# A change to a kernel

A Trainium2 kernel in raw Bass. Each change is traced through the code before it is run; then its result is given, and at the end why.

## The inputs

From the reference program:

~~~python
kernel_name = 'mk_seq_preln_d1_jaxref_r8_3541b8'
~~~

The reference program's inputs, by name, type and shape:

~~~text
L0_attn_x: float32 [16, 256, 128]
L0_attn_Wk: float32 [128, 128]
L0_attn_Wv: float32 [128, 128]
L0_attn_Wq: float32 [128, 128]
L0_attn_Wout: float32 [128, 128]
L0_attn_W0: float32 [128, 128]
L0_attn_W1: float32 [128, 128]
L0_attn_Wg_decay: float32 [1, 128]
L0_attn_bg_decay: float32 [1]
L0_attn_Wg_lr: float32 [1, 128]
L0_attn_bg_lr: float32 [1]
L0_attn_Wg_mom: float32 [1, 128]
L0_attn_bg_mom: float32 [1]
L0_ffn_Wr: float32 [128, 8]
L0_ffn_W1: float32 [8, 128, 512]
L0_ffn_W2: float32 [8, 512, 128]
~~~

## The kernel

This version passes the check below. Parts that the changes do not touch are left out, as marked.

~~~python
from contextlib import ExitStack
import numpy as np
import concourse.bass as bass
from concourse import mybir
ALU = mybir.AluOpType
ACT = mybir.ActivationFunctionType
F32 = mybir.dt.float32
BF16 = mybir.dt.bfloat16
I32 = mybir.dt.int32
U32 = mybir.dt.uint32
AX = mybir.AxisListType.X
P = 128
EPS = 1e-5
ERR_CLIP = 5.0
GRAD_CLIP = 1.0
SCALE = 2.0 / 512.0
CAP_FACTOR = 1.25
GROUP = 4
WK, WKT, WVT, WQ, W0T, W1N, W1T, WOT = range(8)
def build(nc: bass.Bass, x: bass.AP, wpack: bass.AP, wsmall: bass.AP, biases: bass.AP,
          w_up: bass.AP, w_down: bass.AP, out: bass.AP):
    T, D = x.shape
    E, _, F = w_up.shape
    assert D == P
    TILES = T // P
    NB = TILES // GROUP
    COLS = GROUP * P
    CAP = int(CAP_FACTOR * T / E)
    ST = CAP // P
    HALF = CAP // 2
    FC = F // P
    assert NB == 8 and E == 8 and CAP == ST * P and HALF <= 512 and FC == 4
    C_MEAN, C_VAR, C_D, C_ID = D, D + 1, D + 2, D + 2 + E
    ROW = C_ID + 1
    NO_SLOT = float(2 ** 20)
    NO_TOKEN = float(T)
    disp = nc.dram_tensor("disp", [E * CAP, ROW], F32, kind="Internal").ap()
    with ExitStack() as ctx:
        def sb(name, shape, dt=F32):
            return ctx.enter_context(nc.sbuf_tensor(name, shape, dt))
        def sem(name):
            return ctx.enter_context(nc.semaphore(name))
        bank = [ctx.enter_context(nc.psum_tensor(f"bank{i}", [P, 512], F32)) for i in range(8)]
        ident = sb("ident", [P, P])
        centre = sb("centre", [P, P])
# ... lines 46 to 58 left out
        xr = sb("xr", [P, TILES * P])
# ... lines 60 to 70 left out
        ds = sb("ds", [P, 2, COLS])
# ... lines 72 to 89 left out
        rows = sb("rows", [P, TILES, ROW])
# ... lines 91 to 102 left out
        rs2 = sb("rs2", [P, TILES])
        rs2p = sb("rs2p", [P, TILES])
        nmr2 = sb("nmr2", [P, TILES])
        empty = sb("empty", [P, ST, ROW])
        dr = sb("dr", [P, E, ST, ROW])
        ids = sb("ids", [P, 2, ST], I32)
        ve3 = sb("ve3", [P, ST])
        rs3 = sb("rs3", [P, 2, ST])
        tn = sb("tn", [P, CAP])
        tt = sb("tt", [P, CAP])
        dd = sb("dd", [P, ST, E])
        th = sb("th", [P, ST, E])
        den = sb("den", [P, ST, E])
        rat = sb("rat", [P, ST, E])
        esum = sb("esum", [P, ST])
        pm = sb("pm", [P, ST])
        w1r = sb("w1r", [P, 2, F])
        w2r = sb("w2r", [P, 2, FC, P])
        ht = sb("ht", [P, FC, CAP])
        orow = sb("orow", [P, 2, ST, P])
        warm = sb("warm", [P, 2])
        spare = sb("spare", [P, 5])
        def w(k):
            return wts[:, k * P:(k + 1) * P]
        def tile(t, g):
            return t[:, g * P:(g + 1) * P]
        names = """wts_loaded small_loaded ident_ready consts_ready zeros_ready dve_consts empty_ready disp_init
            mv_stat mv_ready veps_ready rstd_ready xn_ready xt_done xnt_ready copied pre_done sig_ready a1_ready
            at_done a1t_ready err_done clip_ready et_done ert_ready dw_done ds1_ready ds_ready d1_ready g1_done
            gt_done setup_mm setup_ready gates_mm gate_step gates_ready upd_step gt_ready g0_mm w0_ready w1_ready
            mz_mm mz_ready n2_ready z_done silu_ready o_done x1_ready x1t_done x1t_ready lg_done
            mx_ready d_ready cand_ready best_ready hot_ready count_ready pos_mm own_ready pos_ready slot_ready
            over_ready idx_ready stat2_done mv2_ready scattered ve2_ready rs2_ready nm_ready base_ready base_ready_v
            rows_ids ve3_ready rs3_ready tn_ready tt_mm tt_ready h_mm h_ready y_mm
            dd_ready th_ready den_ready rat_ready esum_ready pm_ready fin_ready warmed""".split()
        S = {n: sem(n) for n in names}
        x_loaded = [sem(f"x_loaded{i}") for i in range(2)]
        base_stored = [sem(f"base_stored{i}") for i in range(2)]
        dr_loaded = [sem(f"dr_loaded{i}") for i in range(2)]
        w1_loaded = [sem(f"w1_loaded{i}") for i in range(2)]
        w2_loaded = [sem(f"w2_loaded{i}") for i in range(2)]
        sent = [sem(f"sent{i}") for i in range(2)]
        def wait(eng, s, count):
            if isinstance(count, int) and count <= 0:
                return
            eng.wait_ge(S[s] if isinstance(s, str) else s, count)
        block = ctx.enter_context(nc.Block())
        @block.sync
        def _(sp):
            def load_x(i, c):
                if isinstance(i, int) and c < 2:
                    pass
                else:
                    sp.wait_ge(x_loaded[c % 2], 16 * (i + c // 2))
                b = 2 * i + c
                sp.dma_start(xr[:, bass.ds(COLS * b, COLS)].rearrange("p (g d) -> p g d", d=P),
                             x_view[:, bass.ds(GROUP * b, GROUP), :]).then_inc(x_loaded[c % 2], 16)
            x_view = x.rearrange("(n p) d -> p n d", p=P)
            out_view = out.rearrange("(n p) d -> p n d", p=P)
            load_x(0, 0)
            sp.dma_start(wts[:], wpack).then_inc(S["wts_loaded"], 16)
            load_x(0, 1)
            sp.dma_start(gw[:], wsmall).then_inc(S["small_loaded"], 16)
            sp.dma_start(gate_b[:], biases.to_broadcast([P, 3])).then_inc(S["small_loaded"], 16)
            with sp.Fori(0, NB // 2 - 1) as i:
                load_x(i, 2)
                load_x(i, 3)
            sp.wait_ge(S["empty_ready"], 2)
            with sp.Fori(0, E) as e:
                sp.dma_start(disp[bass.ds(CAP * e, CAP), :].rearrange("(p s) c -> p s c", s=ST),
                             empty[:]).then_inc(S["disp_init"], 16)
            def load_weights(i, c):
                e = 2 * i + c
                wait(sp, "h_mm", 2 * FC * (e - 1))
                sp.dma_start(w1r[:, c % 2, :], w_up[bass.ds(e, 1)].rearrange("e d f -> d (e f)")
                             ).then_inc(w1_loaded[c % 2], 16)
                wait(sp, "y_mm", e - 1)
                sp.dma_start(w2r[:, c % 2], w_down[bass.ds(e, 1)].rearrange("e (c p) d -> p (e c) d", p=P)
                             ).then_inc(w2_loaded[c % 2], 16)
            def load_rows(i, c):
                if not (isinstance(i, int) and c < 2):
                    sp.wait_ge(dr_loaded[c % 2], 16 * (i + c // 2))
                e = 2 * i + c
                sp.dma_start(dr[:, bass.ds(e, 1)].rearrange("p e s c -> p (e s c)"),
                             disp[bass.ds(CAP * e, CAP), :].rearrange("(p s) c -> p (s c)", s=ST)
                             ).then_inc(dr_loaded[c % 2], 16)
            load_weights(0, 0)
            load_weights(0, 1)
            sp.wait_ge(S["scattered"], 16 * TILES)
            load_rows(0, 0)
            load_rows(0, 1)
            with sp.Fori(0, E // 2 - 1) as i:
                load_rows(i, 2)
                load_rows(i, 3)
            def store_base(k0, n, made, count):
                sp.wait_ge(S[made], count)
                sp.dma_start(out_view[:, k0:k0 + n, :],
                             xr[:, k0 * P:(k0 + n) * P].rearrange("p (g d) -> p g d", d=P)
                             ).then_inc(base_stored[made == "base_ready"], 16)
            BT = TILES // 4
            store_base(0, BT, "base_ready", 1)
            store_base(2 * BT, 2 * BT, "base_ready_v", 1)
            store_base(BT, BT, "base_ready", 2)
            load_weights(0, 2)
            load_weights(0, 3)
            with sp.Fori(1, E // 2 - 1) as i:
                load_weights(i, 2)
                load_weights(i, 3)
            sp.wait_ge(base_stored[0], 16)
            sp.wait_ge(base_stored[1], 32)
            sp.wait_ge(sent[0], 16 * ST * E // 2)
            sp.wait_ge(sent[1], 16 * ST * E // 2)
        @block.gpsimd
        def _(pool):
            g = nc.gpsimd
            def carry(k):
                g.tensor_tensor(spare[:, k:k + 1], eps[:, 0:1], eps[:, 0:1], ALU.add)
            g.memset(ident[:], 0.0).then_inc(S["ident_ready"], 1)
# ... lines 221 to 245 left out
            def keep_xnt(i, c):
                b = 2 * i + c
                pool.wait_ge(S["xnt_ready"], b + 1)
                g.tensor_copy(xnt_all[:, bass.ds(COLS * b, COLS)], xnt[:]).then_inc(S["copied"], 1)
# ... lines 250 to 284 left out
            def base_scales(h):
                n = TILES // 2
                k = slice(n * h, n * (h + 1))
                wait(pool, "rs2_ready", h)
                g.tensor_tensor(veps[:], rows[:, k, C_VAR], eps[:], ALU.add).then_inc(S["ve2_ready"], 1)
                pool.wait_ge(S["ve2_ready"], h + 1)
                g.tensor_tensor(rs2[:, k], veps[:], neg_half[:], ALU.pow).then_inc(S["rs2_ready"], 1)
            def rstd_rows(i, c):
                e = 2 * i + c
                pool.wait_ge(dr_loaded[c % 2], 16 * (i + c // 2 + 1))
                wait(pool, "rs3_ready", e)
                g.tensor_tensor(ve3[:], dr[:, bass.ds(e, 1), :, C_VAR].rearrange("p e s -> p (e s)"), eps[:, 0:ST], ALU.add).then_inc(S["ve3_ready"], 1)
                pool.wait_ge(S["ve3_ready"], e + 1)
                wait(pool, "dd_ready", e - 1)
                wait(pool, "tn_ready", e - 1)
                g.tensor_tensor(rs3[:, c % 2, :], ve3[:], neg_half[:, 0:ST], ALU.pow).then_inc(S["rs3_ready"], 1)
            def send(i, c):
                e = 2 * i + c
                pool.wait_ge(S["fin_ready"], e + 1)
                carry(c % 2 if c < 2 else 3 + c % 2)
                for s in range(ST):
                    g.indirect_dma_start(
                        out, bass.IndirectOffsetOnAxis(ap=ids[:, c % 2, s:s + 1].bitcast(U32), axis=0),
                        orow[:, c % 2, s, :], None, bounds_check=T - 1, oob_is_err=False
                    ).then_inc(sent[c % 2], 16)
            base_scales(0)
            rstd_rows(0, 0)
            base_scales(1)
            rstd_rows(0, 1)
            rstd_rows(0, 2)
            pool.wait_ge(base_stored[0], 16)
            pool.wait_ge(base_stored[1], 32)
            send(0, 0)
            rstd_rows(0, 3)
            send(0, 1)
            with pool.Fori(1, E // 2 - 1) as i:
                for c in (0, 1):
                    rstd_rows(i, c + 2)
                    send(i, c)
            send(0, E - 2)
            send(0, E - 1)
        @block.scalar
        def _(act):
            a = nc.scalar
            def turn_xn(i, c):
                b = 2 * i + c
                act.wait_ge(S["xt_done"], b + 1)
                wait(act, "err_done", b)
                wait(act, "copied", b)
                a.activation(xnt[:], bank[0][:], ACT.Copy, accum_out=xsum[:, bass.ds(b, 1)]
                             ).then_inc(S["xnt_ready"], 1)
            def sigmoid(i, c):
                b = 2 * i + c
                act.wait_ge(S["pre_done"], b + 1)
                wait(act, "ds_ready", b - 1)
                a.activation(sg[:, c % 2], bank[1][:], ACT.Sigmoid).then_inc(S["sig_ready"], 1)
            def turn_a1(i, c):
                b = 2 * i + c
                act.wait_ge(S["at_done"], b + 1)
                wait(act, "err_done", b)
                a.activation(a1t[:], bank[2][:], ACT.Copy).then_inc(S["a1t_ready"], 1)
            def turn_err(i, c):
                b = 2 * i + c
                act.wait_ge(S["et_done"], b + 1)
                wait(act, "dw_done", b)
                a.activation(ert[:], bank[4][:], ACT.Copy).then_inc(S["ert_ready"], 1)
# ... lines 351 to 369 left out
            def silu(i, c):
                b = 2 * i + c
                act.wait_ge(S["z_done"], b + 1)
                wait(act, "o_done", b)
                a.activation(st[:], bank[0][:], ACT.Silu).then_inc(S["silu_ready"], 1)
            def turn_x1(i, c):
                b = 2 * i + c
                act.wait_ge(S["x1t_done"], b + 1)
                wait(act, "lg_done", b)
                a.activation(x1t[:], bank[2][:], ACT.Copy).then_inc(S["x1t_ready"], 1)
            def base_rows(h):
                act.wait_ge(S["nm_ready"], 3)
                for k in range(TILES // 4 * h, TILES // 4 * (h + 1)):
                    ins = a.activation(tile(xr, k), rows[:, k, 0:D], ACT.Identity, bias=nmr2[:, k:k + 1],
                                       scale=rs2p[:, k:k + 1])
                ins.then_inc(S["base_ready"], 1)
            silu(0, 0)
            silu(0, 1)
# ... lines 388 to 390 left out
                    silu(i, c + 2)
            turn_x1(0, NB - 2)
            turn_x1(0, NB - 1)
            def turn_t(i, c):
                e = 2 * i + c
                act.wait_ge(S["tt_mm"], e + 1)
                wait(act, "h_mm", 2 * FC * e)
                a.activation(tt[:, 0:4 * P], bank[6][:], ACT.Copy)
                a.activation(tt[:, 4 * P:], bank[7][:, 0:P], ACT.Copy).then_inc(S["tt_ready"], 1)
            def relu(i, c):
                e = 2 * i + c
                for k in range(2 * FC):
                    half, f = divmod(k, FC)
                    act.wait_ge(S["h_mm"], 2 * FC * e + k + 1)
                    if k == 0:
                        wait(act, "y_mm", e)
                    a.activation(ht[:, f, half * HALF:(half + 1) * HALF], bank[k % 4][:, 0:HALF], ACT.Relu
                                 ).then_inc(S["h_ready"], 1)
            def tanh(i, c):
                e = 2 * i + c
                act.wait_ge(S["dd_ready"], e + 1)
                wait(act, "rat_ready", e)
                a.activation(th[:], dd[:], ACT.Tanh, scale=0.5).then_inc(S["th_ready"], 1)
            base_rows(0)
            turn_t(0, 0)
            tanh(0, 0)
            relu(0, 0)
            base_rows(1)
            turn_t(0, 1)
            tanh(0, 1)
            relu(0, 1)
# ... lines 422 to 433 left out
        def _(dve):
            v = nc.vector
            def carry():
                v.memset(spare[:, 2:3], 0.0)
# ... lines 438 to 459 left out
            def make_a1(i, c):
                b = 2 * i + c
                dve.wait_ge(S["sig_ready"], b + 1)
                wait(dve, "g1_done", b - 1)
                wait(dve, "ds_ready", b - 1)
                v.tensor_tensor(a1[:, c % 2], bank[1][:], sg[:, c % 2], ALU.mult).then_inc(S["a1_ready"], 1)
            def make_d1(i, c):
                b = 2 * i + c
                dve.wait_ge(S["dw_done"], b + 1)
                dve.wait_ge(S["ds_ready"], b + 1)
                wait(dve, "gt_done", b)
                v.tensor_tensor(d1[:], bank[5][:], ds[:, c % 2], ALU.mult).then_inc(S["d1_ready"], 1)
            def clip_err(i, c):
                b = 2 * i + c
                dve.wait_ge(S["err_done"], b + 1)
                wait(dve, "g1_done", b)
                v.tensor_scalar(er[:], bank[3][:], ERR_CLIP, -ERR_CLIP, ALU.min, ALU.max
                                ).then_inc(S["clip_ready"], 1)
# ... lines 478 to 525 left out
            LIMIT = GRAD_CLIP / SCALE
# ... lines 527 to 546 left out
            def router(i, c):
                b = 2 * i + c
                lg = bank[3][:, 0:GROUP * E].rearrange("p (g e) -> p g e", e=E)
                ps = bank[4][:, 0:GROUP * E].rearrange("p (g e) -> p g e", e=E)
                d = rows[:, bass.ds(GROUP * b, GROUP), C_D:C_D + E]
                def wide(t):
                    return t[:].rearrange("p (g o) -> p g o", o=1).to_broadcast([P, GROUP, E])
                def s0():
                    dve.wait_ge(S["lg_done"], b + 1)
                    v.reduce_max(mx[:], lg, AX).then_inc(S["mx_ready"], 1)
                def s1():
                    dve.wait_ge(S["mx_ready"], b + 1)
                    v.tensor_tensor(d, lg, wide(mx), ALU.subtract).then_inc(S["d_ready"], 1)
                def s2():
                    dve.wait_ge(S["d_ready"], b + 1)
                    v.scalar_tensor_tensor(
                        out=cand[:], in0=d, scalar=0.0,
                        in1=rank[:].rearrange("p (o e) -> p o e", o=1).to_broadcast([P, GROUP, E]),
                        op0=ALU.is_ge, op1=ALU.mult).then_inc(S["cand_ready"], 1)
                def s3():
                    dve.wait_ge(S["cand_ready"], b + 1)
                    v.reduce_max(best[:], cand[:], AX).then_inc(S["best_ready"], 1)
                def s4():
                    dve.wait_ge(S["best_ready"], b + 1)
                    v.tensor_tensor(hot[:, c % 2, 1:, :], cand[:], wide(best), ALU.is_equal
                                    ).then_inc(S["hot_ready"], 1)
                def s5():
                    dve.wait_ge(S["hot_ready"], b + 1)
                    with nc.allow_low_precision("counts up to 32 are exact in bfloat16"):
                        v.reduce_sum(hot[:, 1 - c % 2, 0, :], hot[:, c % 2].rearrange("p g e -> p e g"), AX
                                     ).then_inc(S["count_ready"], 1)
                def s6():
                    dve.wait_ge(S["pos_mm"], b + 1)
                    v.tensor_tensor(own[:], ps, hot[:, c % 2, 1:, :], ALU.mult).then_inc(S["own_ready"], 1)
                def s7():
                    dve.wait_ge(S["own_ready"], b + 1)
                    v.reduce_sum(pos[:], own[:], AX).then_inc(S["pos_ready"], 1)
                def s8():
                    dve.wait_ge(S["pos_ready"], b + 1)
                    v.scalar_tensor_tensor(out=slot[:], in0=best[:], scalar=-float(CAP), in1=pos[:],
                                           op0=ALU.mult, op1=ALU.add).then_inc(S["slot_ready"], 1)
                    v.tensor_scalar(over[:], pos[:], float(CAP), NO_SLOT, ALU.is_ge, ALU.mult
                                    ).then_inc(S["over_ready"], 1)
                def s9():
                    dve.wait_ge(S["over_ready"], b + 1)
                    v.scalar_tensor_tensor(out=idx[:, bass.ds(GROUP * b, GROUP)], in0=slot[:],
                                           scalar=float(E * CAP), in1=over[:], op0=ALU.add, op1=ALU.add
                                           ).then_inc(S["idx_ready"], 1)
                return [s0, s1, s2, s3, s4, s5, s6, s7, s8, s9]
# ... lines 596 to 598 left out
                    def step():
                        if k == 0:
                            dve.wait_ge(S["x1_ready"], b + 1)
                            wait(dve, "mv2_ready", 2 * b)
                            carry()
                        ins = v.bn_stats(stat2[:, k, :], rows[:, bass.ds(GROUP * b + k, 1), 0:D
                                                              ].rearrange("p a d -> p (a d)"))
                        if k == GROUP - 1:
                            ins.then_inc(S["stat2_done"], 1)
                    return step
                def aggr(k):
                    def step():
                        if k == 0:
                            dve.wait_ge(S["stat2_done"], b + 1)
                            carry()
                        ins = v.bn_aggr(mv2[:, k, :], stat2[:, k, :])
                        if k == GROUP - 1:
                            ins.then_inc(S["mv2_ready"], 1)
                    return step
                def put():
                    dve.wait_ge(S["mv2_ready"], 2 * b + 1)
                    v.tensor_copy(rows[:, bass.ds(GROUP * b, GROUP), C_MEAN:C_VAR + 1], mv2[:]
                                  ).then_inc(S["mv2_ready"], 1)
                return [one(k) for k in range(GROUP)], [aggr(k) for k in range(GROUP)] + [put]
            def second(i, c, last=False):
                r = router(i, c - 1)
                s, g = stats2(i, c)
                for step in (r[0], s[0], r[1], s[1], r[2], s[2], r[3], s[3], r[4], g[0], r[5], g[1], r[6], g[2],
                             r[7], g[3], r[8], g[4], r[9]):
                    step()
                if not last:
                    add_x(i, c + 1)
# ... lines 631 to 639 left out
            second(0, NB - 1, last=True)
            for step in router(0, NB - 1):
                step()
            def base_rows():
                for h in range(2):
                    k = slice(TILES // 2 * h, TILES // 2 * (h + 1))
                    dve.wait_ge(S["rs2_ready"], h + 1)
                    v.tensor_scalar(rs2p[:, k], rs2[:, k], 1.0, None, ALU.add).then_inc(S["nm_ready"], 1)
                    v.scalar_tensor_tensor(out=nmr2[:, k], in0=rs2[:, k], scalar=-1.0, in1=rows[:, k, C_MEAN],
                                           op0=ALU.mult, op1=ALU.mult).then_inc(S["nm_ready"], 2)
                    if h == 0:
                        norm_rows(0, 0)
                        scaled(0, 0)
                dve.wait_ge(S["nm_ready"], 6)
                for k in range(TILES // 2, TILES):
                    ins = v.tensor_scalar(tile(xr, k), rows[:, k, 0:D], rs2p[:, k:k + 1], nmr2[:, k:k + 1],
                                          ALU.mult, ALU.add)
                ins.then_inc(S["base_ready_v"], 1)
            def of(e, part):
                return dr[:, bass.ds(e, 1), :, part].rearrange("p e s c -> p (e s) c")
            def norm_rows(i, c):
                e = 2 * i + c
                dve.wait_ge(S["rs3_ready"], e + 1)
                wait(dve, "tt_mm", e)
                row = of(e, slice(0, ROW))
                for s in range(ST):
                    ins = v.tensor_scalar(tn[:, s * P:(s + 1) * P], row[:, s, 0:D], row[:, s, C_MEAN:C_MEAN + 1],
                                          rs3[:, c % 2, s:s + 1], ALU.subtract, ALU.mult)
                ins.then_inc(S["tn_ready"], 1)
            def scaled(i, c):
                e = 2 * i + c
                wait(dve, "th_ready", e)
                v.tensor_tensor(dd[:], of(e, slice(C_D, C_D + E)),
                                rs3[:, c % 2].rearrange("p (s o) -> p s o", o=1).to_broadcast([P, ST, E]),
                                ALU.mult).then_inc(S["dd_ready"], 1)
            def pmax(i, c):
                e = 2 * i + c
                dve.wait_ge(S["th_ready"], e + 1)
                v.tensor_scalar(den[:], th[:], -1.0, 1.0, ALU.mult, ALU.add).then_inc(S["den_ready"], 1)
                dve.wait_ge(S["den_ready"], e + 1)
                v.reciprocal(rat[:], den[:]).then_inc(S["rat_ready"], 1)
                dve.wait_ge(S["rat_ready"], e + 1)
                v.scalar_tensor_tensor(out=den[:], in0=th[:], scalar=1.0, in1=rat[:], op0=ALU.add,
                                       op1=ALU.mult).then_inc(S["esum_ready"], 1)
                dve.wait_ge(S["esum_ready"], 2 * e + 1)
                v.reduce_sum(esum[:], den[:], AX).then_inc(S["esum_ready"], 1)
                dve.wait_ge(S["esum_ready"], 2 * e + 2)
                v.reciprocal(pm[:], esum[:]).then_inc(S["pm_ready"], 1)
            def finish(i, c, first):
                e = 2 * i + c
                if not first:
                    dve.wait_ge(sent[c % 2], 16 * ST * (i + c // 2))
                v.tensor_copy(ids[:, c % 2].rearrange("p (s o) -> p s o", o=1),
                              of(e, slice(C_ID, C_ID + 1)).bitcast(I32))
                dve.wait_ge(S["y_mm"], e + 1)
                dve.wait_ge(S["pm_ready"], e + 1)
                row = of(e, slice(0, ROW))
                for s in range(ST):
                    y = bank[4][:, s * P:(s + 1) * P] if s < 4 else bank[5][:, 0:P]
                    ins = v.scalar_tensor_tensor(out=orow[:, c % 2, s, :], in0=y, scalar=pm[:, s:s + 1],
                                                 in1=row[:, s, 0:D], op0=ALU.mult, op1=ALU.add)
                ins.then_inc(S["fin_ready"], 1)
            def expert(i, c, first=False, last=False):
                if not last:
                    norm_rows(i, c + 1)
                pmax(i, c)
                if not last:
                    scaled(i, c + 1)
                finish(i, c, first)
            base_rows()
            expert(0, 0, first=True)
            expert(0, 1, first=True)
            with dve.Fori(0, E // 2 - 2) as i:
# ... lines 713 to 717 left out
        def _(pe):
            t = nc.tensor
            def turn(dst, src, n=GROUP):
                for k in range(n):
                    ins = t.transpose(tile(dst, k), tile(src, k), ident[:])
                return ins
            def turn_xn(i, c):
                b = 2 * i + c
                pe.wait_ge(S["xn_ready"], b + 1)
                wait(pe, "xnt_ready", b)
                turn(bank[0], xn[:, c % 2]).then_inc(S["xt_done"], 1)
# ... lines 729 to 735 left out
            def turn_a1(i, c):
                b = 2 * i + c
                pe.wait_ge(S["a1_ready"], b + 1)
                wait(pe, "a1t_ready", b)
                turn(bank[2], a1[:, c % 2]).then_inc(S["at_done"], 1)
# ... lines 741 to 748 left out
            def turn_err(i, c):
                b = 2 * i + c
                pe.wait_ge(S["clip_ready"], b + 1)
                wait(pe, "ert_ready", b)
                turn(bank[4], er).then_inc(S["et_done"], 1)
# ... lines 754 to 760 left out
            def grad1(i, c):
                for k in range(GROUP):
                    ins = t.matmul(bank[6][:, 0:P], tile(er, k), tile(a1[:, c % 2], k), start=False, stop=False,
                                   skip_group_check=True)
                ins.then_inc(S["g1_done"], 1)
# ... lines 766 to 818 left out
            def hidden(i, c):
                b = 2 * i + c
                wait(pe, "silu_ready", b)
                t.matmul(bank[0][:], mz[:], xnt_all[:, bass.ds(COLS * b, COLS)], start=True, stop=True
                         ).then_inc(S["z_done"], 1)
# ... lines 824 to 830 left out
            def turn_x1(i, c):
                b = 2 * i + c
                pe.wait_ge(S["x1_ready"], b + 1)
                wait(pe, "x1t_ready", b)
                for k in range(GROUP):
                    ins = t.transpose(tile(bank[2], k), x1_tile(i, c, k), ident[:])
                ins.then_inc(S["x1t_done"], 1)
            def x1_tile(i, c, k):
                return rows[:, GROUP * (2 * i + c) + k, 0:D]
# ... lines 840 to 846 left out
            def positions(i, c):
                b = 2 * i + c
                pe.wait_ge(S["hot_ready"], b + 1)
                wait(pe, "count_ready", b)
                wait(pe, "own_ready", b)
                ps = bank[4][:, 0:GROUP * E]
                h = hot[:, c % 2]
                t.matmul(ps, upper[:], h[:, 1:, :].rearrange("p g e -> p (g e)"), start=True, stop=False)
                for k in range(GROUP):
                    n = GROUP - k
                    ins = t.matmul(ps[:, k * E:].rearrange("p (g e) -> p g e", e=E), ones[:],
                                   h[:, k:k + 1, :].to_broadcast([P, n, E]), start=False,
                                   stop=(k == GROUP - 1))
                ins.then_inc(S["pos_mm"], 1)
# ... lines 861 to 873 left out
                if b + 2 < NB:
                    hidden(0, b + 2)
            positions(0, NB - 1)
            def turn_t(i, c):
                e = 2 * i + c
                pe.wait_ge(S["tn_ready"], e + 1)
                wait(pe, "tt_ready", e)
                for s in range(ST):
                    o = tile(bank[6], s) if s < 4 else bank[7][:, 0:P]
                    ins = t.transpose(o, tile(tn, s), ident[:])
                ins.then_inc(S["tt_mm"], 1)
            def layer1(i, c):
                e = 2 * i + c
                pe.wait_ge(S["tt_ready"], e + 1)
                pe.wait_ge(w1_loaded[c % 2], 16 * (i + c // 2 + 1))
                for k in range(2 * FC):
                    half, f = divmod(k, FC)
                    if k >= 4:
                        pe.wait_ge(S["h_ready"], 2 * FC * e + k - 3)
                    t.matmul(bank[k % 4][:, 0:HALF], w1r[:, c % 2, f * P:(f + 1) * P],
                             tt[:, half * HALF:(half + 1) * HALF], start=True, stop=True
                             ).then_inc(S["h_mm"], 1)
            def layer2(i, c):
                e = 2 * i + c
                pe.wait_ge(S["h_ready"], 2 * FC * (e + 1))
                pe.wait_ge(w2_loaded[c % 2], 16 * (i + c // 2 + 1))
                wait(pe, "fin_ready", e)
                for s in range(ST):
                    y = tile(bank[4], s) if s < 4 else bank[5][:, 0:P]
                    for f in range(FC):
                        ins = t.matmul(y, ht[:, f, s * P:(s + 1) * P], w2r[:, c % 2, f, :],
                                       start=(f == 0), stop=(f == FC - 1))
                ins.then_inc(S["y_mm"], 1)
            turn_t(0, 0)
            with pe.Fori(0, E // 2 - 1) as i:
                for c in (0, 1):
                    layer1(i, c)
                    turn_t(i, c + 1)
                    layer2(i, c)
            layer1(0, E - 2)
            turn_t(0, E - 1)
            layer2(0, E - 2)
            layer1(0, E - 1)
            layer2(0, E - 1)
def kernel(**inputs):
    import concourse.bacc as bacc
    from concourse.bass_utils import run_bass_kernel_spmd
    a = {k.removeprefix("L0_"): np.asarray(v) for k, v in inputs.items()}
    x = a["attn_x"]
    Wk, Wv, Wq, Wout, W0, W1 = (a["attn_" + n] for n in ("Wk", "Wv", "Wq", "Wout", "W0", "W1"))
    arrays = {
        "x": np.ascontiguousarray(x.reshape(-1, x.shape[-1])),
        "wpack": np.ascontiguousarray(np.concatenate([Wk, Wk.T, Wv.T, Wq, W0.T, W1, W1.T, Wout.T], axis=1)),
        "wsmall": np.ascontiguousarray(np.concatenate(
            [a["attn_Wg_decay"].T, a["attn_Wg_lr"].T, a["attn_Wg_mom"].T, a["ffn_Wr"]], axis=1)),
        "biases": np.concatenate([a["attn_bg_decay"], a["attn_bg_lr"], a["attn_bg_mom"]])[None, :],
        "w_up": np.ascontiguousarray(a["ffn_W1"]),
        "w_down": np.ascontiguousarray(a["ffn_W2"]),
    }
    nc = bacc.Bacc("TRN2", target_bir_lowering=False, num_devices=1)
    args = [nc.dram_tensor(f"in_{n}", v.shape, mybir.dt.from_np(v.dtype), kind="ExternalInput").ap()
            for n, v in arrays.items()]
    y = nc.dram_tensor("out_y", arrays["x"].shape, F32, kind="ExternalOutput").ap()
    build(nc, *args, y)
    r = run_bass_kernel_spmd(nc, [{f"in_{n}": v for n, v in arrays.items()}], core_ids=[0])
    return r.results[0]["out_y"].reshape(x.shape)
~~~

## The check

Each version is built for the chip and then run in the instruction-level simulator with its race detector on. The run must end, and the outputs must be finite and agree with the reference within bounds. A version can fail by a data race, a semaphore race, a deadlock, NaN or inf, wrong values, a read of memory that it has not written, or a refusal by the build. The simulator fills memory that was never written with NaN and refuses most reads of bytes that still belong to an earlier tile.

## Change 1, to the kernel above

~~~diff
--- before.py
+++ after.py
@@ -6,6 +6,7 @@
 ACT = mybir.ActivationFunctionType
 F32 = mybir.dt.float32
 BF16 = mybir.dt.bfloat16
+F32R = mybir.dt.float32r
 I32 = mybir.dt.int32
 U32 = mybir.dt.uint32
 AX = mybir.AxisListType.X
@@ -29,6 +30,7 @@
     ST = CAP // P
     HALF = CAP // 2
     FC = F // P
+    BT = TILES // 4
     assert NB == 8 and E == 8 and CAP == ST * P and HALF <= 512 and FC == 4
     C_MEAN, C_VAR, C_D, C_ID = D, D + 1, D + 2, D + 2 + E
     ROW = C_ID + 1
@@ -105,25 +107,33 @@
         nmr2 = sb("nmr2", [P, TILES])
         empty = sb("empty", [P, ST, ROW])
         dr = sb("dr", [P, E, ST, ROW])
+        w1_in = dr[:].rearrange("p e s c -> p (e s c)")[:, 0:E * F]
         ids = sb("ids", [P, 2, ST], I32)
         ve3 = sb("ve3", [P, ST])
         rs3 = sb("rs3", [P, 2, ST])
-        tn = sb("tn", [P, CAP])
-        tt = sb("tt", [P, CAP])
+        tt_hi = sb("tt_hi", [P, CAP])
+        tt_lo = sb("tt_lo", [P, CAP])
         dd = sb("dd", [P, ST, E])
         th = sb("th", [P, ST, E])
         den = sb("den", [P, ST, E])
         rat = sb("rat", [P, ST, E])
         esum = sb("esum", [P, ST])
         pm = sb("pm", [P, ST])
-        w1r = sb("w1r", [P, 2, F])
-        w2r = sb("w2r", [P, 2, FC, P])
+        yscale = sb("yscale", [P, ST])
+        w1_hi = sb("w1_hi", [P, E, F])
+        w1_lo = sb("w1_lo", [P, E, F])
+        w2 = sb("w2", [P, E, FC, P])
         ht = sb("ht", [P, FC, CAP])
         orow = sb("orow", [P, 2, ST, P])
         warm = sb("warm", [P, 2])
         spare = sb("spare", [P, 5])
         def w(k):
             return wts[:, k * P:(k + 1) * P]
+        def y_tile(s):
+            o = bank[(4, 5, 3)[s // 2]][:, s % 2 * P:(s % 2 + 1) * P]
+            return o, min(s | 1, ST - 1)
+        def f32r(ap):
+            return ap.bitcast(F32R)
         def tile(t, g):
             return t[:, g * P:(g + 1) * P]
         names = """wts_loaded small_loaded ident_ready consts_ready zeros_ready dve_consts empty_ready disp_init
@@ -133,14 +143,12 @@
             mz_mm mz_ready n2_ready z_done silu_ready o_done x1_ready x1t_done x1t_ready lg_done
             mx_ready d_ready cand_ready best_ready hot_ready count_ready pos_mm own_ready pos_ready slot_ready
             over_ready idx_ready stat2_done mv2_ready scattered ve2_ready rs2_ready nm_ready base_ready base_ready_v
-            rows_ids ve3_ready rs3_ready tn_ready tt_mm tt_ready h_mm h_ready y_mm
+            rows_ids ve3_ready rs3_ready w_up_loaded w_down_loaded centred hi_ready lo_ready tt_mm tt_hi_ready
+            tt_lo_ready h_mm h_ready y_mm base_stored yscale_ready
             dd_ready th_ready den_ready rat_ready esum_ready pm_ready fin_ready warmed""".split()
         S = {n: sem(n) for n in names}
         x_loaded = [sem(f"x_loaded{i}") for i in range(2)]
-        base_stored = [sem(f"base_stored{i}") for i in range(2)]
         dr_loaded = [sem(f"dr_loaded{i}") for i in range(2)]
-        w1_loaded = [sem(f"w1_loaded{i}") for i in range(2)]
-        w2_loaded = [sem(f"w2_loaded{i}") for i in range(2)]
         sent = [sem(f"sent{i}") for i in range(2)]
         def wait(eng, s, count):
             if isinstance(count, int) and count <= 0:
@@ -167,18 +175,12 @@
             with sp.Fori(0, NB // 2 - 1) as i:
                 load_x(i, 2)
                 load_x(i, 3)
+            sp.dma_start(w1_in.rearrange("p (e f) -> p e f", f=F), w_up.rearrange("e d f -> d e f")).then_inc(S["w_up_loaded"], 16)
+            sp.dma_start(w2[:], w_down.rearrange("e (c p) d -> p e c d", p=P)).then_inc(S["w_down_loaded"], 16)
             sp.wait_ge(S["empty_ready"], 2)
             with sp.Fori(0, E) as e:
                 sp.dma_start(disp[bass.ds(CAP * e, CAP), :].rearrange("(p s) c -> p s c", s=ST),
                              empty[:]).then_inc(S["disp_init"], 16)
-            def load_weights(i, c):
-                e = 2 * i + c
-                wait(sp, "h_mm", 2 * FC * (e - 1))
-                sp.dma_start(w1r[:, c % 2, :], w_up[bass.ds(e, 1)].rearrange("e d f -> d (e f)")
-                             ).then_inc(w1_loaded[c % 2], 16)
-                wait(sp, "y_mm", e - 1)
-                sp.dma_start(w2r[:, c % 2], w_down[bass.ds(e, 1)].rearrange("e (c p) d -> p (e c) d", p=P)
-                             ).then_inc(w2_loaded[c % 2], 16)
             def load_rows(i, c):
                 if not (isinstance(i, int) and c < 2):
                     sp.wait_ge(dr_loaded[c % 2], 16 * (i + c // 2))
@@ -186,30 +188,24 @@
                 sp.dma_start(dr[:, bass.ds(e, 1)].rearrange("p e s c -> p (e s c)"),
                              disp[bass.ds(CAP * e, CAP), :].rearrange("(p s) c -> p (s c)", s=ST)
                              ).then_inc(dr_loaded[c % 2], 16)
-            load_weights(0, 0)
-            load_weights(0, 1)
+            sp.wait_ge(S["centred"], E)
             sp.wait_ge(S["scattered"], 16 * TILES)
             load_rows(0, 0)
             load_rows(0, 1)
             with sp.Fori(0, E // 2 - 1) as i:
                 load_rows(i, 2)
                 load_rows(i, 3)
-            def store_base(k0, n, made, count):
+            def store_base(q, made, count):
+                k0 = BT * q
                 sp.wait_ge(S[made], count)
-                sp.dma_start(out_view[:, k0:k0 + n, :],
-                             xr[:, k0 * P:(k0 + n) * P].rearrange("p (g d) -> p g d", d=P)
-                             ).then_inc(base_stored[made == "base_ready"], 16)
-            BT = TILES // 4
-            store_base(0, BT, "base_ready", 1)
-            store_base(2 * BT, 2 * BT, "base_ready_v", 1)
-            store_base(BT, BT, "base_ready", 2)
-            load_weights(0, 2)
-            load_weights(0, 3)
-            with sp.Fori(1, E // 2 - 1) as i:
-                load_weights(i, 2)
-                load_weights(i, 3)
-            sp.wait_ge(base_stored[0], 16)
-            sp.wait_ge(base_stored[1], 32)
+                sp.dma_start(out_view[:, k0:k0 + BT, :],
+                             xr[:, k0 * P:(k0 + BT) * P].rearrange("p (g d) -> p g d", d=P)
+                             ).then_inc(S["base_stored"], 16)
+            store_base(0, "base_ready", 1)
+            store_base(1, "base_ready_v", 1)
+            store_base(2, "base_ready_v", 2)
+            store_base(3, "base_ready", 2)
+            sp.wait_ge(S["base_stored"], 16 * 4)
             sp.wait_ge(sent[0], 16 * ST * E // 2)
             sp.wait_ge(sent[1], 16 * ST * E // 2)
         @block.gpsimd
@@ -295,25 +291,24 @@
                 wait(pool, "rs3_ready", e)
                 g.tensor_tensor(ve3[:], dr[:, bass.ds(e, 1), :, C_VAR].rearrange("p e s -> p (e s)"), eps[:, 0:ST], ALU.add).then_inc(S["ve3_ready"], 1)
                 pool.wait_ge(S["ve3_ready"], e + 1)
-                wait(pool, "dd_ready", e - 1)
-                wait(pool, "tn_ready", e - 1)
+                wait(pool, "yscale_ready", e - 1)
                 g.tensor_tensor(rs3[:, c % 2, :], ve3[:], neg_half[:, 0:ST], ALU.pow).then_inc(S["rs3_ready"], 1)
+            def send_tile(c, s):
+                g.indirect_dma_start(
+                    out, bass.IndirectOffsetOnAxis(ap=ids[:, c % 2, s:s + 1].bitcast(U32), axis=0),
+                    orow[:, c % 2, s, :], None, bounds_check=T - 1, oob_is_err=False
+                ).then_inc(sent[c % 2], 16)
             def send(i, c):
-                e = 2 * i + c
-                pool.wait_ge(S["fin_ready"], e + 1)
-                carry(c % 2 if c < 2 else 3 + c % 2)
+                pool.wait_ge(S["fin_ready"], ST * (2 * i + c + 1))
+                carry(c % 2 if c < 2 else 3)
                 for s in range(ST):
-                    g.indirect_dma_start(
-                        out, bass.IndirectOffsetOnAxis(ap=ids[:, c % 2, s:s + 1].bitcast(U32), axis=0),
-                        orow[:, c % 2, s, :], None, bounds_check=T - 1, oob_is_err=False
-                    ).then_inc(sent[c % 2], 16)
+                    send_tile(c, s)
             base_scales(0)
+            base_scales(1)
             rstd_rows(0, 0)
-            base_scales(1)
             rstd_rows(0, 1)
             rstd_rows(0, 2)
-            pool.wait_ge(base_stored[0], 16)
-            pool.wait_ge(base_stored[1], 32)
+            pool.wait_ge(S["base_stored"], 16 * 4)
             send(0, 0)
             rstd_rows(0, 3)
             send(0, 1)
@@ -322,7 +317,9 @@
                     rstd_rows(i, c + 2)
                     send(i, c)
             send(0, E - 2)
-            send(0, E - 1)
+            for s in range(ST):
+                pool.wait_ge(S["fin_ready"], ST * (E - 1) + s + 1)
+                send_tile(E - 1, s)
         @block.scalar
         def _(act):
             a = nc.scalar
@@ -377,9 +374,15 @@
                 act.wait_ge(S["x1t_done"], b + 1)
                 wait(act, "lg_done", b)
                 a.activation(x1t[:], bank[2][:], ACT.Copy).then_inc(S["x1t_ready"], 1)
-            def base_rows(h):
-                act.wait_ge(S["nm_ready"], 3)
-                for k in range(TILES // 4 * h, TILES // 4 * (h + 1)):
+            def weights_hi(i, c):
+                e = 2 * i + c
+                act.wait_ge(S["centred"], e + 1)
+                a.activation(f32r(w1_hi[:, bass.ds(e, 1), :]),
+                             bank[6 + c][:].rearrange("p (o f) -> p o f", o=1), ACT.Copy
+                             ).then_inc(S["hi_ready"], 1)
+            def base_rows(q, made):
+                act.wait_ge(S["nm_ready"], made)
+                for k in range(BT * q, BT * (q + 1)):
                     ins = a.activation(tile(xr, k), rows[:, k, 0:D], ACT.Identity, bias=nmr2[:, k:k + 1],
                                        scale=rs2p[:, k:k + 1])
                 ins.then_inc(S["base_ready"], 1)
@@ -391,19 +394,22 @@
                     silu(i, c + 2)
             turn_x1(0, NB - 2)
             turn_x1(0, NB - 1)
+            with act.Fori(0, E // 2) as i:
+                for c in (0, 1):
+                    weights_hi(i, c)
             def turn_t(i, c):
                 e = 2 * i + c
                 act.wait_ge(S["tt_mm"], e + 1)
                 wait(act, "h_mm", 2 * FC * e)
-                a.activation(tt[:, 0:4 * P], bank[6][:], ACT.Copy)
-                a.activation(tt[:, 4 * P:], bank[7][:, 0:P], ACT.Copy).then_inc(S["tt_ready"], 1)
+                a.activation(f32r(tt_hi[:, 0:4 * P]), bank[6][:], ACT.Copy)
+                a.activation(f32r(tt_hi[:, 4 * P:]), bank[7][:, 0:P], ACT.Copy).then_inc(S["tt_hi_ready"], 1)
             def relu(i, c):
                 e = 2 * i + c
                 for k in range(2 * FC):
                     half, f = divmod(k, FC)
                     act.wait_ge(S["h_mm"], 2 * FC * e + k + 1)
                     if k == 0:
-                        wait(act, "y_mm", e)
+                        wait(act, "y_mm", ST * e)
                     a.activation(ht[:, f, half * HALF:(half + 1) * HALF], bank[k % 4][:, 0:HALF], ACT.Relu
                                  ).then_inc(S["h_ready"], 1)
             def tanh(i, c):
@@ -411,11 +417,11 @@
                 act.wait_ge(S["dd_ready"], e + 1)
                 wait(act, "rat_ready", e)
                 a.activation(th[:], dd[:], ACT.Tanh, scale=0.5).then_inc(S["th_ready"], 1)
-            base_rows(0)
+            base_rows(0, 3)
             turn_t(0, 0)
             tanh(0, 0)
             relu(0, 0)
-            base_rows(1)
+            base_rows(3, 6)
             turn_t(0, 1)
             tanh(0, 1)
             relu(0, 1)
@@ -640,34 +646,38 @@
             second(0, NB - 1, last=True)
             for step in router(0, NB - 1):
                 step()
-            def base_rows():
-                for h in range(2):
-                    k = slice(TILES // 2 * h, TILES // 2 * (h + 1))
-                    dve.wait_ge(S["rs2_ready"], h + 1)
-                    v.tensor_scalar(rs2p[:, k], rs2[:, k], 1.0, None, ALU.add).then_inc(S["nm_ready"], 1)
-                    v.scalar_tensor_tensor(out=nmr2[:, k], in0=rs2[:, k], scalar=-1.0, in1=rows[:, k, C_MEAN],
-                                           op0=ALU.mult, op1=ALU.mult).then_inc(S["nm_ready"], 2)
-                    if h == 0:
-                        norm_rows(0, 0)
-                        scaled(0, 0)
-                dve.wait_ge(S["nm_ready"], 6)
-                for k in range(TILES // 2, TILES):
+            def weights_lo(i, c):
+                e = 2 * i + c
+                dve.wait_ge(S["hi_ready"], e + 1)
+                v.tensor_tensor(f32r(w1_lo[:, bass.ds(e, 1), :]),
+                                bank[6 + c][:].rearrange("p (o f) -> p o f", o=1), w1_hi[:, bass.ds(e, 1), :],
+                                ALU.subtract).then_inc(S["lo_ready"], 1)
+            with dve.Fori(0, E // 2) as i:
+                for c in (0, 1):
+                    weights_lo(i, c)
+            def base_scales(h):
+                k = slice(TILES // 2 * h, TILES // 2 * (h + 1))
+                dve.wait_ge(S["rs2_ready"], h + 1)
+                v.tensor_scalar(rs2p[:, k], rs2[:, k], 1.0, None, ALU.add).then_inc(S["nm_ready"], 1)
+                v.scalar_tensor_tensor(out=nmr2[:, k], in0=rs2[:, k], scalar=-1.0, in1=rows[:, k, C_MEAN],
+                                       op0=ALU.mult, op1=ALU.mult).then_inc(S["nm_ready"], 2)
+                dve.wait_ge(S["nm_ready"], 3 * (h + 1))
+            def base_rows(q):
+                for k in range(BT * q, BT * (q + 1)):
                     ins = v.tensor_scalar(tile(xr, k), rows[:, k, 0:D], rs2p[:, k:k + 1], nmr2[:, k:k + 1],
                                           ALU.mult, ALU.add)
                 ins.then_inc(S["base_ready_v"], 1)
             def of(e, part):
                 return dr[:, bass.ds(e, 1), :, part].rearrange("p e s c -> p (e s) c")
-            def norm_rows(i, c):
+            def rest_t(i, c):
+                e = 2 * i + c
+                dve.wait_ge(S["tt_hi_ready"], e + 1)
+                v.tensor_tensor(f32r(tt_lo[:, 0:4 * P]), bank[6][:], tt_hi[:, 0:4 * P], ALU.subtract)
+                v.tensor_tensor(f32r(tt_lo[:, 4 * P:]), bank[7][:, 0:P], tt_hi[:, 4 * P:], ALU.subtract
+                                ).then_inc(S["tt_lo_ready"], 1)
+            def scaled(i, c):
                 e = 2 * i + c
                 dve.wait_ge(S["rs3_ready"], e + 1)
-                wait(dve, "tt_mm", e)
-                row = of(e, slice(0, ROW))
-                for s in range(ST):
-                    ins = v.tensor_scalar(tn[:, s * P:(s + 1) * P], row[:, s, 0:D], row[:, s, C_MEAN:C_MEAN + 1],
-                                          rs3[:, c % 2, s:s + 1], ALU.subtract, ALU.mult)
-                ins.then_inc(S["tn_ready"], 1)
-            def scaled(i, c):
-                e = 2 * i + c
                 wait(dve, "th_ready", e)
                 v.tensor_tensor(dd[:], of(e, slice(C_D, C_D + E)),
                                 rs3[:, c % 2].rearrange("p (s o) -> p s o", o=1).to_broadcast([P, ST, E]),
@@ -685,28 +695,36 @@
                 v.reduce_sum(esum[:], den[:], AX).then_inc(S["esum_ready"], 1)
                 dve.wait_ge(S["esum_ready"], 2 * e + 2)
                 v.reciprocal(pm[:], esum[:]).then_inc(S["pm_ready"], 1)
+                dve.wait_ge(S["pm_ready"], e + 1)
+                wait(dve, "fin_ready", ST * e)
+                v.tensor_tensor(yscale[:], pm[:], rs3[:, c % 2], ALU.mult).then_inc(S["yscale_ready"], 1)
             def finish(i, c, first):
                 e = 2 * i + c
                 if not first:
                     dve.wait_ge(sent[c % 2], 16 * ST * (i + c // 2))
                 v.tensor_copy(ids[:, c % 2].rearrange("p (s o) -> p s o", o=1),
                               of(e, slice(C_ID, C_ID + 1)).bitcast(I32))
-                dve.wait_ge(S["y_mm"], e + 1)
-                dve.wait_ge(S["pm_ready"], e + 1)
+                dve.wait_ge(S["yscale_ready"], e + 1)
                 row = of(e, slice(0, ROW))
                 for s in range(ST):
-                    y = bank[4][:, s * P:(s + 1) * P] if s < 4 else bank[5][:, 0:P]
-                    ins = v.scalar_tensor_tensor(out=orow[:, c % 2, s, :], in0=y, scalar=pm[:, s:s + 1],
-                                                 in1=row[:, s, 0:D], op0=ALU.mult, op1=ALU.add)
-                ins.then_inc(S["fin_ready"], 1)
+                    y, last = y_tile(s)
+                    if s % 2 == 0:
+                        dve.wait_ge(S["y_mm"], ST * e + last + 1)
+                    v.scalar_tensor_tensor(out=orow[:, c % 2, s, :], in0=y, scalar=yscale[:, s:s + 1],
+                                           in1=row[:, s, 0:D], op0=ALU.mult, op1=ALU.add
+                                           ).then_inc(S["fin_ready"], 1)
             def expert(i, c, first=False, last=False):
-                if not last:
-                    norm_rows(i, c + 1)
                 pmax(i, c)
                 if not last:
+                    rest_t(i, c + 1)
                     scaled(i, c + 1)
                 finish(i, c, first)
-            base_rows()
+            base_scales(0)
+            base_rows(1)
+            rest_t(0, 0)
+            base_scales(1)
+            base_rows(2)
+            scaled(0, 0)
             expert(0, 0, first=True)
             expert(0, 1, first=True)
             with dve.Fori(0, E // 2 - 2) as i:
@@ -874,47 +892,59 @@
                 if b + 2 < NB:
                     hidden(0, b + 2)
             positions(0, NB - 1)
-            def turn_t(i, c):
-                e = 2 * i + c
-                pe.wait_ge(S["tn_ready"], e + 1)
-                wait(pe, "tt_ready", e)
+            pe.wait_ge(S["w_up_loaded"], 16)
+            def centre_w(i, c):
+                e = 2 * i + c
+                wait(pe, "lo_ready", e - 1)
+                t.matmul(bank[6 + c % 2][:], centre[:], w1_in[:, bass.ds(F * e, F)],
+                         start=True, stop=True).then_inc(S["centred"], 1)
+            centre_w(0, 0)
+            centre_w(0, 1)
+            with pe.Fori(0, E // 2 - 1) as i:
+                centre_w(i, 2)
+                centre_w(i, 3)
+            def turn_t(e):
+                pe.wait_ge(dr_loaded[e % 2], 16 * (e // 2 + 1))
+                wait(pe, "tt_lo_ready", e)
                 for s in range(ST):
                     o = tile(bank[6], s) if s < 4 else bank[7][:, 0:P]
-                    ins = t.transpose(o, tile(tn, s), ident[:])
+                    ins = t.transpose(o, dr[:, e, s, 0:D], ident[:])
                 ins.then_inc(S["tt_mm"], 1)
-            def layer1(i, c):
-                e = 2 * i + c
-                pe.wait_ge(S["tt_ready"], e + 1)
-                pe.wait_ge(w1_loaded[c % 2], 16 * (i + c // 2 + 1))
+            def layer1(e):
+                pe.wait_ge(S["tt_lo_ready"], e + 1)
                 for k in range(2 * FC):
                     half, f = divmod(k, FC)
+                    if k == 3:
+                        wait(pe, "fin_ready", ST * e)
                     if k >= 4:
                         pe.wait_ge(S["h_ready"], 2 * FC * e + k - 3)
-                    t.matmul(bank[k % 4][:, 0:HALF], w1r[:, c % 2, f * P:(f + 1) * P],
-                             tt[:, half * HALF:(half + 1) * HALF], start=True, stop=True
-                             ).then_inc(S["h_mm"], 1)
-            def layer2(i, c):
-                e = 2 * i + c
-                pe.wait_ge(S["h_ready"], 2 * FC * (e + 1))
-                pe.wait_ge(w2_loaded[c % 2], 16 * (i + c // 2 + 1))
-                wait(pe, "fin_ready", e)
+                    cols, o = slice(half * HALF, (half + 1) * HALF), bank[k % 4][:, 0:HALF]
+                    hi, lo = f32r(tile(w1_hi[:, e], f)), f32r(tile(w1_lo[:, e], f))
+                    t.matmul(o, hi, f32r(tt_hi[:, cols]), start=True, stop=False)
+                    t.matmul(o, lo, f32r(tt_hi[:, cols]), start=False, stop=False)
+                    t.matmul(o, hi, f32r(tt_lo[:, cols]), start=False, stop=True).then_inc(S["h_mm"], 1)
+            def layer2(e):
                 for s in range(ST):
-                    y = tile(bank[4], s) if s < 4 else bank[5][:, 0:P]
+                    if s == 0:
+                        pe.wait_ge(S["h_ready"], 2 * FC * e + FC)
+                    if (s + 1) * P > HALF >= s * P:
+                        pe.wait_ge(S["h_ready"], 2 * FC * (e + 1))
+                    y, last = y_tile(s)
+                    if s % 2 == 0:
+                        wait(pe, "fin_ready", ST * (e - 1) + last + 1)
                     for f in range(FC):
-                        ins = t.matmul(y, ht[:, f, s * P:(s + 1) * P], w2r[:, c % 2, f, :],
+                        ins = t.matmul(y, ht[:, f, s * P:(s + 1) * P], w2[:, e, f, :],
                                        start=(f == 0), stop=(f == FC - 1))
-                ins.then_inc(S["y_mm"], 1)
-            turn_t(0, 0)
-            with pe.Fori(0, E // 2 - 1) as i:
-                for c in (0, 1):
-                    layer1(i, c)
-                    turn_t(i, c + 1)
-                    layer2(i, c)
-            layer1(0, E - 2)
-            turn_t(0, E - 1)
-            layer2(0, E - 2)
-            layer1(0, E - 1)
-            layer2(0, E - 1)
+                    if s == last:
+                        ins.then_inc(S["y_mm"], s % 2 + 1)
+            pe.wait_ge(S["lo_ready"], E)
+            turn_t(0)
+            pe.wait_ge(S["w_down_loaded"], 16)
+            for e in range(E):
+                layer1(e)
+                if e + 1 < E:
+                    turn_t(e + 1)
+                layer2(e)
 def kernel(**inputs):
     import concourse.bacc as bacc
     from concourse.bass_utils import run_bass_kernel_spmd
~~~

### Trace

1. The diff in order.
- Constants: F32R; BT=TILES//4 hoisted.
- SBUF: `w1_in` is a view of `dr`; tt_hi/tt_lo replace tn/tt; yscale added; w1_hi, w1_lo and w2 replace w1r/w2r. `y_tile` uses banks 4, 5, 3.
- Semaphores: w1/w2_loaded, tn_ready, tt_ready and the base_stored pair go; w_up_loaded, w_down_loaded, centred, hi/lo_ready, tt_hi/tt_lo_ready, yscale_ready and one base_stored arrive.
- SP: two whole weight loads; load_rows behind `centred`; four store_base calls.
- Pool: base_scales(1) earlier, rs3 wait on yscale_ready, fin_ready counted per tile, last send split.
- ACT: weights_hi, f32r turn_t, base_rows(q, made), y_mm scaled by ST.
- DVE: weights_lo, base_scales/base_rows, rest_t, yscale, per-tile finish.
- PE: centre_w, raw-row transposes, three matmuls per hidden tile, paired layer2, unrolled loop.

2. Sizes. NB=8 and GROUP=4 give TILES=32, T=4096, CAP=640, ST=5, HALF=320, F=512, ROW=139, BT=8. `dr` has 8·5·139=5560 floats a partition and `w1_in` takes 4096, in bounds. SBUF grows by 3·16384−8192+20, about 40 KiB. Several allocations are left out, so the total cannot be formed; the large printed ones (xr 16384, rows 17792, dr 22240, ht 10240, orow 5120 bytes) are far below the roughly 208 KiB that the Trainium skill's SBUF page gives as usable.

3. Can load_rows overwrite `w1_in` while the PE still reads it? PE waits w_up_loaded 16, then eight centre_w calls each increment `centred` on their matmul. SP waits `centred` ≥ 8 before the first row load. All readers of the view are finished by then.

4. Banks 6 and 7 during centring. e=0 goes to 6 and e=1 to 7 without a wait; e=2 (i=0, c=2) waits lo_ready 1, e=3 waits 2, e=7 (i=2, c=3) waits 6. ACT hi(e) waits centred e+1; DVE lo(e) waits hi_ready e+1 and reads the same bank afterwards. So ACT, DVE and PE take turns on each bank. Before turn_t(0) the PE waits lo_ready 8, which also proves all w1_hi writes. Earlier readers of banks 6/7 include gradient updates, and their lines are partly left out; hidden and the positions come after the final weights in PE order.

5. Legality of the split. w1_hi, w1_lo, tt_hi and tt_lo are written through `f32r(...)` and read by matmuls through f32r on both operands. Each subtraction has one PSUM and one SBUF input. A moving operand has 320 columns, below 512. The centring matmul is fp32 with 512 columns, exactly one bank.

6. Algebra. matmul gives centre.T @ W1. If `centre` is I−1/D (its fill is left out, the name fits), x·(centre W1) equals (x−mean)·W1. The positive rstd passes through ReLU and the linear second layer, so it can be applied as yscale=pm·rs3. Dropping lo·lo loses very little. Empty rows go out of bounds at the scatter. Values stay the same to rounding.

7. turn_t/rest_t. PE turn_t(0) waits dr_loaded[0] 16; turn_t(3) waits dr_loaded[1] 32 and tt_lo_ready 3; turn_t(7) waits 64 and 7. Bank 6/7 therefore have had both their readers for the previous expert. ACT turn_t(e) waits h_mm 8e; h_mm is incremented on the third matmul of each group, and matmuls complete in program order, so tt_hi and tt_lo are both free. DVE writes tt_lo only after tt_hi_ready e+1, which inherits that. No overwrite remains.

8. layer1 and bank 3. Does y tile 4 in bank 3 collide with hidden tile k=3? `if k == 3: wait(pe, "fin_ready", ST * e)`: for e=1 that is 5, after finish(0) read it. Within layer1, k=4 waits h_ready 8e+1 and k=7 waits 8e+4, each freeing its bank. For layer2, s=4 writes bank 3 after s=2 has waited h_ready 8(e+1), since 384>320≥256 holds at s=2, so relu k=7 has read bank 3. Tiles s=0 and 1 need columns 0..255, all from the first half, covered by 8e+4.

9. y_mm counts. Increments are 2 at s=1, 2 at s=3, 1 at s=4: five per expert. DVE waits 5e+2, 5e+4, 5e+5: e=0 gives 2, 4, 5; e=3 gives 17, 19, 20; e=7 gives 37, 39, 40. Neither tile of a bank is read until the PE has finished both. The second tile's start=True clears bits of the first, but per the Trainium skill's PSUM page the data stay, and the first group is complete. PE reuse waits are fin_ready 5(e−1)+2, +4, +5: e=1 gives 2, 4, 5, matching reads of banks 4, 5, 3. relu's y_mm 5e guards ht.

10. yscale and rs3. yscale(e) waits pm_ready e+1 and fin_ready 5e, so no finish still reads it. Pool rstd(e) waits yscale_ready e−1, meaning yscale(e−2) is written; scaled(e−2) finished earlier, because pmax waited th_ready. So the slot is free. The removed pm_ready wait in finish is replaced by yscale_ready e+1. tanh(e) waits dd_ready e+1, and scaled(e) comes after pmax(e−1)'s esum wait, protecting th.

11. Base rows. DVE waits nm_ready 3, handles q=1 (tiles 8..15), then rest_t(0), waits rs2_ready 2 and nm_ready 6, then q=2 (16..23). ACT does q=0 after 3, q=3 (24..31) after 6. Pool's two base_scales run back to back with rs2_ready 1 protecting veps. rows variance for the second half must be ready already: Pool scatters all rows before this place, its waits being in left-out lines. SP stores need base_ready 1, v 1, v 2, base_ready 2, each incremented in that engine's order. base_stored is only waited at 64, its full total.

12. Could the k=3 wait deadlock? PE at layer1(1), k=3 needs finish(0). DVE before it runs pmax(0), rest_t(1), scaled(1). rest_t(1) needs ACT turn_t(1), behind relu(0) and base_rows(3, 6); PE turn_t(1) is issued before layer2(0). base_rows(3) needs nm_ready 6, produced before expert(0). rs3 for e=1 and 2 precede Pool's base_stored wait; rs3_ready 3 needs yscale_ready 1, which precedes finish(0). scaled(3) needs rstd(3), after send(0), whose stores depend on ACT's q=3 work already past. In a middle trip, rstd(4) needs yscale 3, made in pmax(2). finish(e) waits sent of e−2, whose send needs fin 5(e−1). All chains run forward.

13. Sends. send(e) waits 5(e+1); the last expert waits 36..40, one per tile, and uses ids slot 7%2=1. The ids copy stands before those DVE operations in a FIFO queue, so fin_ready 36 covers it. Dropping carry there leaves each DMA directly behind its wait. sent totals remain 320 each. carry(3) is in range of spare.

14. Weighing: no failure was followed through. The riskiest new accesses are row loads over `w1_in`, closed by `sp.wait_ge(S["centred"], E)`, and bank 3's double use, closed by the fin_ready wait at k=3 and layer2's h_ready wait at s=2. Residual doubt lies in the unseen fill of centre, hidden bank 6/7 use, and the f32r rules. The forecast is a pass.

Verdict before the run: it passes the check (chance of passing: 85 in 100).

### Result

The version passed the check.

## Why change 1 passed

A near version failed with a data race:

~~~text
PsumBankConflict: PSUM bank conflict (core 0): DVE READ(bank4) and the earlier PE WRITE(bank4) both use PSUM bank 4, partitions 0-31, and nothing orders them: the earlier instruction is PE instruction #499 and engine DVE is only synchronized with PE instructions through #487.
Prior Instruction I-2426 :  PE Matmult out=[dt.float32@bank4_set+384:[[512, 128], [1, 128]]] in=[dt.float32@w2_set+384:[[4096, 128], [1, 128]], dt.float32@ht_set+2304:[[2560, 128], [1, 128]]] start_tensor_calc=False stop_tensor_calc=True tile_size=(128, 128) tile_position=(0, 0)  update:S[y_mm]++1
[cut]
~~~

From that version to this one:

~~~diff
--- before.py
+++ after.py
@@ -130,4 +130,7 @@
         def w(k):
             return wts[:, k * P:(k + 1) * P]
+        def y_tile(s):
+            o = bank[(4, 5, 3)[s // 2]][:, s % 2 * P:(s % 2 + 1) * P]
+            return o, min(s | 1, ST - 1)
         def f32r(ap):
             return ap.bitcast(F32R)
@@ -705,6 +708,7 @@
                 row = of(e, slice(0, ROW))
                 for s in range(ST):
-                    y = bank[4][:, s * P:(s + 1) * P] if s < 4 else bank[5][:, 0:P]
-                    dve.wait_ge(S["y_mm"], ST * e + s + 1)
+                    y, last = y_tile(s)
+                    if s % 2 == 0:
+                        dve.wait_ge(S["y_mm"], ST * e + last + 1)
                     v.scalar_tensor_tensor(out=orow[:, c % 2, s, :], in0=y, scalar=yscale[:, s:s + 1],
                                            in1=row[:, s, 0:D], op0=ALU.mult, op1=ALU.add
@@ -911,4 +915,6 @@
                 for k in range(2 * FC):
                     half, f = divmod(k, FC)
+                    if k == 3:
+                        wait(pe, "fin_ready", ST * e)
                     if k >= 4:
                         pe.wait_ge(S["h_ready"], 2 * FC * e + k - 3)
@@ -924,10 +930,12 @@
                     if (s + 1) * P > HALF >= s * P:
                         pe.wait_ge(S["h_ready"], 2 * FC * (e + 1))
-                    wait(pe, "fin_ready", ST * (e - 1) + s + 1)
-                    y = tile(bank[4], s) if s < 4 else bank[5][:, 0:P]
+                    y, last = y_tile(s)
+                    if s % 2 == 0:
+                        wait(pe, "fin_ready", ST * (e - 1) + last + 1)
                     for f in range(FC):
                         ins = t.matmul(y, ht[:, f, s * P:(s + 1) * P], w2[:, e, f, :],
                                        start=(f == 0), stop=(f == FC - 1))
-                    ins.then_inc(S["y_mm"], 1)
+                    if s == last:
+                        ins.then_inc(S["y_mm"], s % 2 + 1)
             pe.wait_ge(S["lo_ready"], E)
             turn_t(0)
~~~

The output tiles of layer2 sit two to a PSUM bank, and DVE reads them while PE goes on to later tiles, so bank 4 could most easily break. The near version read tile `s` after `y_mm` reached `ST * e + s + 1`. Reading tile 0 then needed only tile 0, while PE wrote tiles 1, 2 and 3 at other columns of bank 4.

The message shows this. PE #499 writes `bank4_set+384`, which is tile 3, and DVE is synchronized only through #487. That is likely the last matmul of tile 0, with four matmuls a tile. The message does not name the DVE tile.

Now `y_tile` puts tiles 0,1 in bank 4, tiles 2,3 in bank 5 and tile 4 in bank 3. `dve.wait_ge(S["y_mm"], ST * e + last + 1)` waits 2, 4 and 5 for expert 0, so both tiles of a bank are finished. `wait(pe, "fin_ready", ST * (e - 1) + last + 1)` holds PE until both were read in the previous expert. Bank 3 is shared with hidden tiles: the wait at `k == 3` holds the next hidden tile until DVE has read tile 4, and the `h_ready` wait at s=2 holds tile 4 until relu k=7 has read bank 3.

The message supplies the deciding rule, and the Trainium skill's PSUM page agrees: two engines must not use one bank and quadrant at once, even at disjoint columns.

The trace in hindsight. The forecast was right. Step 9 decided it: `y_mm` targets 2, 4, 5, then 17, 19, 20, then 37, 39, 40, and "Neither tile of a bank is read until the PE has finished both". Step 8 closed bank 3. The final step named the `w1_in` overlay and bank 3 as riskiest and passed over the bank 4 pair, though step 9 had closed it. Steps 4, 6 and 11 rested partly on left-out lines: earlier use of banks 6 and 7, the fill of `centre`, and readiness of the second half of `rows`. The pass settles these, and the f32r and space doubts, for build and simulator. A chip was not run.

To carry over. When per-tile semaphore counts let DVE read matmul results earlier, check which tiles share a PSUM bank and make each read wait for the last PE write in that bank, and each rewrite wait for its last read.
